# A change to a kernel

A Trainium2 kernel in raw Bass. Each change is traced through the code before it is run; then its result is given, and at the end why.

## The inputs

From the reference program:

~~~python
kernel_name = 'mk_xattn_ffn_d2_seqx_r4_8ab025'
~~~

The reference program's inputs, by name, type and shape:

~~~text
x: float32 [32, 112, 256]
ctx_1024: float32 [32, 375, 256]
L0_xattn_Wq: float32 [256, 1024]
L0_xattn_Wk: float32 [256, 1024]
L0_xattn_Wv: float32 [256, 1024]
L0_xattn_Wo: float32 [1024, 256]
L0_xattn_bo: float32 [256]
L0_ffn_w1: float32 [1024, 256]
L0_ffn_conv_w: float32 [1024, 1, 3]
L0_ffn_conv_b: float32 [1024]
L0_ffn_w2: float32 [256, 1024]
L1_xattn_Wq: float32 [256, 256]
L1_xattn_Wk: float32 [256, 256]
L1_xattn_Wv: float32 [256, 256]
L1_xattn_Wo: float32 [256, 256]
L1_xattn_q_norm_w: float32 [16]
L1_xattn_k_norm_w: float32 [16]
L1_ffn_w1: float32 [1024, 256]
L1_ffn_b1: float32 [1024]
L1_ffn_w2: float32 [256, 1024]
L1_ffn_b2: float32 [256]
~~~

## The kernel

This version passes the check below. Parts that the changes do not touch are left out, as marked.

~~~python
from contextlib import ExitStack
import numpy as np
import concourse.bass as bass
from concourse import mybir
F32 = mybir.dt.float32
F32R = mybir.dt.float32r
BF16 = mybir.dt.bfloat16
ALU = mybir.AluOpType
ACT = mybir.ActivationFunctionType
AX_X = mybir.AxisListType.X
P = 128
ROUND = 12582912.0
WHOLE = 8388608.0
LN_EPS = 1e-5
# ... lines 15 to 21 stand in the diff
        self.sem, self.per = sem, per
        self.base = self.n = 0
        self.round = None
    def begin(self, b):
# ... lines 26 to 30 left out
    def link(self, eng, ins):
        self.n += 1
        ins.then_inc(self.sem, 1)
        done = self.n if self.round is None else self.round * self.per + (self.base + self.n)
        eng.wait_ge(self.sem, done)
def xattn_ffn_kernel(nc, A, x3_dram, out):
    B, T, D = A["x"].shape
    S = A["ctx"].shape[2]
    INNER = A["wq0"].shape[1]
    F = A["f0w1T"].shape[1]
    H = 16
    DH0 = INNER // H
    DH1 = D // H
    DC = D // P
    IC = INNER // P
    FC = F // P
    KT = 3
    SK = S // KT
    SE = S + S % 2
    HT = 4
    assert SK * KT == S and SK <= P and IC == 8 and FC == 8 and DC == 2 and HT * T <= 512
    CH = 4
# ... lines 53 to 55 left out
    assert B * D <= IC * SE + KT * INNER + 3 * KT * D and NCH * DC * CW <= 4 * DC * INNER
    G = H
    PAIRS = H // 2
    HEADS1 = [8 * c + n for c in range(DC) for n in (0, 4, 2, 6, 1, 5, 3, 7)]
    with ExitStack() as ctx:
        def sb(name, shape, dt=F32):
            return ctx.enter_context(nc.sbuf_tensor(name, shape, dt))
        def sem(name):
            return ctx.enter_context(nc.semaphore(name))
        ps = ctx.enter_context(nc.psum_tensor("ps", [P, 4, 512], F32))
        pt = ctx.enter_context(nc.psum_tensor("pt", [P, 2, 512], F32))
        pa = ctx.enter_context(nc.psum_tensor("pa", [P, 2, 512], F32))
        pt_b0, pt_b1 = (pt[:, n, :].bitcast(BF16) for n in range(2))
        pa_b0 = pa[:, 0, :].bitcast(BF16)
        ident = sb("ident", [P, P])
        identb = sb("identb", [P, P], BF16)
        ones = sb("ones", [P, P])
        mask1 = sb("mask1", [P, 4])
        nhalf = sb("nhalf", [P, KT * H])
# ... lines 75 to 115 left out
        prob_first = sb("prob", [T, 4, S])
        prob_rings = [prob_first[:, :, :], f1w_room[0:T, 0:4 * S].rearrange("p (h s) -> p h s", h=4)]
        def prob(p, n):
            return prob_rings[p % 4 // 2][:, 2 * (p % 2) + n, :]
        probT = sb("probT", [SK, 8, KT, T])
# ... lines 121 to 127 left out
        xr = sb("xr", [T, D])
# ... lines 129 to 140 left out
        krs = sb("krs", [SK, 3, KT * H])
        qsq = hr[:, 0:D]
        q1b = sb("q1b", [T, D])
        qrs = sb("qrs", [T, 3, H])
        kT1 = sb("kT1", [P, DC, S])
        v1 = sb("v1", [SK, KT, H // 2, 4, DH1])
        q1 = q0_room[:, IC * T:IC * T + DC * 4 * T].rearrange("p (c m t) -> p c m t", c=DC, m=4)
        nmx = sb("nmx", [T, 2 * H])
        rsum = sb("rsum", [T, 2 * H])
        rinv = sb("rinv", [T, 2 * H])
# ... lines 151 to 160 left out
        outc = flat(probT)[0:T, 0:CH * D].rearrange("p (c d) -> p c d", c=CH)
# ... lines 162 to 168 left out
        hidden_a = [ps[:, 0:2, 0:CW], ps[:, 2:4, 0:CW], pt[:, 0:2, 0:CW]]
# ... lines 170 to 173 left out
        names = (
            "const_in wk0_in wv0_in wkv1_in f0w1_in f0w2_in late_in w_hi w_lo ident_ready zeros_ready "
            "wsum_ready wsum_done w_quant f1w1_in f1w2_in "
            "x_in ctx_in cT_hi cT_lo k0_ready k0_sb v0_ready v0_sb var0 rstd0 xn0_ready xT0_ready xT0_sb "
# ... lines 178 to 184 stand in the diff
        ).split()
# ... lines 186 to 191 stand in the diff
        OPENING, MIDDLE, CLOSING = range(3)
        def pair_of(i, part):
            if part == OPENING:
                return 0, i
            if part == CLOSING:
                return 1, i
# ... lines 198 to 203 stand in the diff
        def _(sp):
            def load_w(dst, src, name):
                sp.dma_start(dst, src).then_inc(s[name], 16)
            def load_ctx(k):
# ... lines 208 to 210 left out
            load_w(ident[:], A["ident"], "ident_ready")
# ... lines 212 to 215 left out
            small = [(mask1, "mask1"), (bo, "bo"), (ropq, "ropq"), (ropk, "ropk"), (nwq, "nwq"),
# ... lines 217 to 253 left out
            sp.wait_ge(s["pv"], at(0, CLOSING, B - 1))
# ... lines 255 to 269 left out
        def _(pe):
# ... lines 271 to 292 left out
            def v0_terms(i, first=0, end=len(TERMS)):
                t, half = i // 2, i % 2
                return exact3(v0_bank(i), lambda l, c: cT[l][:, c, t * SK:(t + 1) * SK],
                              lambda r, c: wv0[r][:, c, half * 512:(half + 1) * 512], first, end)
            def x0_transpose(k):
                pe.wait_ge(s["k0_sb"], k * IC + IC)
                pe.wait_ge(s["xn0_ready"], k + 1)
                for c in range(DC):
                    last = pe.transpose(ps[:, 0, c * T:(c + 1) * T], xn0[:, c * P:(c + 1) * P], ident[0:T, 0:T])
                last.then_inc(s["xT0_ready"], 1)
            def q0_proj(k, g, heads=range(HT)):
                pe.wait_ge(s["v0_sb"], k * 6 + (g + 1))
                pe.wait_ge(s["xT0_sb"], k + 1)
                for j in heads:
# ... lines 307 to 309 left out
                if HT - 1 in heads:
                    last.then_inc(s["q0_ready"], 1)
            def scores(i, part, b):
                layer, p = pair_of(i, part)
                if part != OPENING or i >= 2:
                    pe.wait_ge(s["exped"], at(i - 1, part, b))
                for n in range(2):
                    if layer == 0:
                        r = DH0 * n
                        q, k = q0[r:r + DH0, p, :], kT0[r:r + DH0, p, 0:S]
                    else:
                        h = HEADS1[2 * p + n]
                        r = 64 * (h % 8 // 4)
                        q, k = q1[r:r + 64, h // 8, h % 4, :], kT1[r:r + 64, h // 8, :]
# ... lines 324 to 329 stand in the diff
                        pe.wait_ge(s["pT_odd" if n else "pT_even"], at(i, part, b))
                    for t in range(KT):
                        last = pe.transpose(pt[0:SK, n, t * T:(t + 1) * T],
                                            prob(i, n)[:, t * SK:(t + 1) * SK], ident[0:T, 0:T])
                    last.then_inc(s["pT"], 1)
            def values0(i, part, b):
                p = pair_of(i, part)[1]
                pe.wait_ge(s["pT_even"], at(i + 1, part, b))
                pe.wait_ge(s["pT_odd"], at(i + 1, part, b))
                for t in range(KT):
                    for n in range(2):
                        r = DH0 * n
                        h = 2 * p + n
                        last = pe.matmul(pa[r:r + DH0, p // HT, (p % HT) * T:(p % HT + 1) * T],
                                         v0[0:SK, t, h * DH0:(h + 1) * DH0], probT[:, 2 * (i % 4) + n, t, :],
                                         start=(t == 0), stop=(t == KT - 1))
                last.then_inc(s["pv"], 1)
            def values1(i, part, b):
                p = pair_of(i, part)[1]
                pe.wait_ge(s["pT_even"], at(i + 2, part, b))
                pe.wait_ge(s["pT_odd"], at(i + 2, part, b))
                for t in range(KT):
                    for n in range(4):
                        pair, odd = HEADS1[2 * p + n] // 2, HEADS1[2 * p + n] % 2
                        r = 32 * (pair % 4)
                        vals = v1[:, t, pair, 2 * odd:2 * odd + 2, :].rearrange("p a e -> p (a e)")
                        last = pe.matmul(pa[r:r + 32, 1, (pair // 4) * T:(pair // 4 + 1) * T], vals,
                                         probT[:, (2 * (i % 4) + n) % 8, t, :],
                                         start=(odd == 0 and t == 0), stop=(odd == 1 and t == KT - 1))
                last.then_inc(s["pv"], 2)
            def kv1_proj(b, t):
                exact3(ps[0:SK, t, :], lambda l, c: cT[l][:, c, t * SK:(t + 1) * SK],
# ... lines 362 to 366 left out
                last.then_inc(s["wo1_ready"], 1)
            def wo0_product(b, half):
                pe.wait_ge(s["o_sb"], b * 3 + (half + 1))
                for j in range(HT * half, HT * half + HT):
# ... lines 371 to 397 stand in the diff
                        pe.wait_ge(s["o_sb"], b * 3 + 3)
                    if i >= 3 and i % 2 == 1 and pair_of(i - 3, part)[0] == 0:
                        values0(i - 3, part, b)
                        values0(i - 2, part, b)
                    if i >= 3 and pair_of(i - 3, part) in ((1, 0), (1, 2), (1, 4), (1, 6)):
                        values1(i - 3, part, b)
                    if part != CLOSING and i >= count - 2:
                        k = 0 if part == OPENING else b + 1
                        if i == count - 2:
                            pe.wait_ge(s["exped"], at(count - 1, part, b))
                        kv1_proj(k, i - (count - 2))
                if part != CLOSING:
                    pe.wait_ge(s["exped"], at(count, part, b))
                    kv1_proj(k, 2)
                if part == MIDDLE:
                    wo1_product(b)
                turn(count - 1, part, b)
                if part == CLOSING:
                    values1(PAIRS - 2, part, b)
                    wo1_product(b)
                else:
                    values0(count - 2, part, b)
                    wo0_product(k, 0)
            def rest(b, last_batch):
                values0(G - 1, MIDDLE, b - 1)
                if not last_batch:
                    pe.wait_ge(s["kv1_sb"], b * KT + KT)
# ... lines 425 to 429 left out
                if not last_batch:
# ... lines 431 to 435 left out
                for c in range(DC):
                    last = pe.transpose(pt_b0[:, c * T:(c + 1) * T], xq[:, c * P:(c + 1) * P], identb[0:T, 0:T])
                last.then_inc(s["xqT_ready"], 1)
                pe.wait_ge(s["diag_ready"], b + 1)
                pe.matmul(pa[:, 1, 0:T], ones[0:T, :], diag[:], start=True, stop=True).then_inc(s["rb_ready"], 1)
                if not last_batch:
# ... lines 442 to 454 left out
                for j in range(FC):
                    if j % HT == 0:
                        pe.wait_ge(s["y_ready"], b * 2 + (j // HT + 1))
                    last = pe.transpose(pa[0:T, j // HT, (j % HT) * P:(j % HT + 1) * P], th[:, j, :], ident[:])
                    if j % HT == HT - 1:
                        last.then_inc(s["yT_ready"], 1)
                if not last_batch:
# ... lines 462 to 465 left out
                for j in range(FC):
                    if j % HT == 0:
                        pe.wait_ge(s["hq_ready"], b * 2 + (j // HT + 1))
                    last = pe.transpose((pt_b0, pt_b1)[j // HT][:, (j % HT) * T:(j % HT + 1) * T],
                                        hq[:, j * P:(j + 1) * P], identb[0:T, 0:T])
# ... lines 471 to 473 left out
                for c in range(DC):
                    for t in range(KT):
                        last = pe.transpose(pa[:, c, t * SK:(t + 1) * SK], k1b[:, t, c * P:(c + 1) * P],
                                            ident[0:SK, 0:SK])
                    last.then_inc(s["k1T_ready"], 1)
                for j in range(FC):
                    if j % HT == 0:
                        pe.wait_ge(s["hqT_sb"], b * 2 + (j // HT + 1))
                    last = pe.matmul(pt[0:T, 0, 0:D], hqT[:, j, :], f0w2[:, j, :], start=(j == 0), stop=(j == FC - 1))
                last.then_inc(s["ffn_ready"], 1)
                if not last_batch:
                    pe.wait_ge(s["q0_sb"], b * 2 + 3)
                    scores(0, MIDDLE, b)
                    v0_proj(b + 1, [3])
                pe.wait_ge(s["xn2_ready"], b + 1)
                for c in range(DC):
                    last = pe.transpose(pt[:, 0, c * T:(c + 1) * T], xn[:, c * P:(c + 1) * P], ident[0:T, 0:T])
                last.then_inc(s["xn2T_ready"], 1)
                if not last_batch:
                    q0_proj(b + 1, 1, range(1, HT))
                pe.wait_ge(s["k1T_sb"], b * DC + DC)
                pe.wait_ge(s["xn2T_sb"], b + 1)
                for c in range(DC):
                    last = pe.matmul(pa[0:T, 0, 0:D], xn2T[:, c, :], wq1[:, c, :], start=(c == 0), stop=(c == DC - 1))
                last.then_inc(s["q1_ready"], 1)
                if not last_batch:
                    v0_terms(4, 0, 2)
                    pe.wait_ge(s["v0_sb"], b * 6 + 10)
                    pe.wait_ge(s["q0_sb"], b * 2 + 4)
# ... lines 503 to 509 stand in the diff
                        scores(i, CLOSING, b)
            def weight_sum(n):
                pe.wait_ge(s["wsum_ready"], n + 1)
                pe.matmul(pt[:, 0, n:n + 1], ones[:], wmean[:, n:n + 1], start=True, stop=True)\
# ... lines 514 to 536 left out
            for i in range(AHEAD):
                scores(i, OPENING, 0)
            attention(OPENING, 0)
            pe.wait_ge(s["w_quant"], 2)
            with pe.Fori(0, B - 1) as b:
                rest(b, False)
                attention(MIDDLE, b)
            rest(B - 1, True)
            attention(CLOSING, B - 1)
# ... lines 546 to 556 left out
            pe.transpose(pt[0:1, 0, 0:T], t8[0:T, 0, 0:1], ident[0:T, 0:T]).then_inc(s["g_ready"], 1)
            pe.wait_ge(s["g_used"], 2)
            pe.matmul(pt[:, 1, 0:1], ones[0:1, :], t8[0:1, 1, 0:1], start=True, stop=True).then_inc(s["g_ready"], 1)
# ... lines 560 to 585 left out
            pe.transpose(pt[0:1, 0, 0:P], t8[:, 2, 0:1], ident[:]).then_inc(s["g_ready"], 1)
            pe.wait_ge(s["g_used"], 4)
            pe.matmul(pt[:, 1, 0:1], ones[0:1, :], t8[0:1, 3, 0:1], start=True, stop=True).then_inc(s["g_ready"], 1)
# ... lines 589 to 593 left out
            def second(c, n):
# ... lines 595 to 598 left out
                dst = (pt if n < 2 else pa)[0:T, n % 2, 0:D]
# ... lines 600 to 608 left out
            for n in range(2):
                last = pe.matmul(pa[0:T, n, 0:D], ones[:, 0:T], dg2[:, n, :], start=True, stop=True)
# ... lines 611 to 620 left out
        def _(act):
            def copy(dst, src):
                return act.activation(dst, src, ACT.Copy)
            def ctx_hi(k):
                act.wait_ge(s["ctx_in"], k * 16 + 16)
                copy(cT[0][:, :, 0:S], craw[:]).then_inc(s["cT_hi"], 1)
            def k0_copy(k, pieces):
                for j in pieces:
                    act.wait_ge(s["k0_ready"], k * IC + (j + 1))
                    copy(kT0[:, j, 0:S], ps[:, (j + 1) % 4, 0:S]).then_inc(s["k0_sb"], 1)
            def x0_copy(k):
                act.wait_ge(s["xT0_ready"], k + 1)
                copy(xn0T[:], ps[:, 0, 0:DC * T].rearrange("p (c t) -> p c t", c=DC)).then_inc(s["xT0_sb"], 1)
            def v0_copy(k, pieces):
                for i in pieces:
                    act.wait_ge(s["v0_ready"], k * 6 + (i + 1))
# ... lines 637 to 658 stand in the diff
                copy(k1[:, t, :], ps[0:SK, t, 0:D])
                act.activation(k1a[:, t, :], ps[0:SK, t, 0:D], ACT.Square)
                copy(v1[:, t, :, 0:4:3, :], ps[0:SK, t, D:2 * D].rearrange("p (j o e) -> p j o e", o=2, e=DH1))\
                    .then_inc(s["kv1_sb"], 1)
            def attention(part, b):
                count = G if part == MIDDLE else PAIRS
                k = 0 if part == OPENING else b + 1
                for i in range(count):
                    if part == MIDDLE and i == LEAD + PAIRS + 2:
                        o1_copy(part, b)
                    if part != CLOSING and i == count - 2:
                        act.wait_ge(s["pv"], at(count - HT, part, b))
                        copy(oT[:, 0:HT, :], pa[:, 0, 0:HT * T].rearrange("p (j t) -> p j t", j=HT))\
                            .then_inc(s["o_sb"], 1)
                    if i >= 1:
                        turned(i - 1, part, b)
                    if i + AHEAD < count:
# ... lines 676 to 682 stand in the diff
                turned(count - 1, part, b)
                if part != CLOSING:
                    kv1_copy(k, 2)
# ... lines 686 to 694 stand in the diff
                copy(oT1[:], pa[:, 1, 0:DC * T].rearrange("p (j t) -> p j t", j=DC)).then_inc(s["o_sb"], 1)
            def rest(b, last_batch):
                if not last_batch:
                    ctx_hi(b + 1)
                act.wait_ge(s["pv"], at(G, MIDDLE, b - 1))
                copy(oT[:, HT:IC, :], pa[:, 1, 0:HT * T].rearrange("p (j t) -> p j t", j=HT)).then_inc(s["o_sb"], 1)
                if not last_batch:
                    k0_copy(b + 1, range(0, 4))
                act.wait_ge(s["xqT_ready"], b + 1)
                copy(xqT[:], pt_b0[:, 0:DC * T].rearrange("p (c t) -> p c t", c=DC)).then_inc(s["xqT_sb"], 1)
                act.wait_ge(s["rb_ready"], b + 1)
                copy(rb[:], pa[:, 1, 0:T]).then_inc(s["rb_sb"], 1)
                if not last_batch:
                    k0_copy(b + 1, [4])
                for j in range(FC):
                    if j % HT == 0:
                        act.wait_ge(s["h_sb"], b * 2 + (j // HT + 1))
                    act.activation(z[:, j, :], hp[:, j, 0:T], ACT.Identity, bias=convb[:, j:j + 1],
                                   scale=convw[:, j, 0:1]).then_inc(s["conv0"], 1)
                if not last_batch:
                    k0_copy(b + 1, [5, 6])
                for n in range(2):
                    act.wait_ge(s["conv_ready"], b * 2 + (n + 1))
                    act.activation(th[:, HT * n:HT * n + HT, :], z[:, HT * n:HT * n + HT, :], ACT.Tanh, scale=0.5)\
                        .then_inc(s["tanh_ready"], 1)
                    if n == 0 and not last_batch:
                        k0_copy(b + 1, [7])
                if not last_batch:
# ... lines 723 to 725 left out
                act.activation(hr[:, F // 2:F], pa[0:T, 1, :], ACT.Copy, scale=am[:, 4:5]).then_inc(s["hr_ready"], 1)
                if not last_batch:
                    v0_copy(b + 1, [2])
                for n, bank in enumerate((pt_b0, pt_b1)):
                    act.wait_ge(s["hqT_ready"], b * 2 + (n + 1))
                    copy(hqT[:, HT * n:HT * n + HT, :], bank[:, 0:HT * T].rearrange("p (c t) -> p c t", c=HT))\
                        .then_inc(s["hqT_sb"], 1)
                for c in range(DC):
                    act.wait_ge(s["k1T_ready"], b * DC + (c + 1))
                    copy(kT1[:, c, :], pa[:, c, 0:S]).then_inc(s["k1T_sb"], 1)
                if not last_batch:
                    v0_copy(b + 1, [3])
                act.wait_ge(s["xn2T_ready"], b + 1)
                copy(xn2T[:], pt[:, 0, 0:DC * T].rearrange("p (c t) -> p c t", c=DC)).then_inc(s["xn2T_sb"], 1)
# ... lines 740 to 746 stand in the diff
                    v0_copy(b + 1, [4])
                else:
                    query_copies(b)
                    for i in range(AHEAD):
                        exps(i, CLOSING, b)
            for n, (dst, src, arrived) in enumerate(((wk0, stage[0][:], "wk0_in"), (wv0, stage[1][:], "wv0_in"))):
                act.wait_ge(s[arrived], 16)
                copy(flat(dst[0], F32R), src).then_inc(s["w_hi"], 1)
# ... lines 755 to 760 left out
            copy(flat(wkv1[0], F32R), stage[0][:, 0:DC * 2 * D]).then_inc(s["w_hi"], 1)
# ... lines 762 to 765 left out
            for i in range(AHEAD):
                exps(i, OPENING, 0)
            attention(OPENING, 0)
            with act.Fori(0, B - 1) as b:
                rest(b, False)
                attention(MIDDLE, b)
            rest(B - 1, True)
            attention(CLOSING, B - 1)
            for n, w in enumerate((f1w1, f1w2)):
                for c in range(DC):
                    act.wait_ge(s["wT_ready"], 2 * n + c + 1)
                    src = ps[:, 2 * n + c, :].bitcast(BF16)
                    if n == 0:
                        copy(w[:, c, :], src).then_inc(s["wT_sb"], 1)
                    else:
                        copy(w[:, :, c * P:(c + 1) * P], src.rearrange("p (f d) -> p f d", f=FC))\
                            .then_inc(s["wT_sb"], 1)
            def centre(c):
                for n in range(CH):
                    row = x3_all[:, bass.ds(c * CH + n, 1), :].rearrange("p a d -> p (a d)")
                    act.activation(x3n[:, n, :], row, ACT.Relu,
                                   bias=row_scale[:, 1, bass.ds(c * CH + n, 1)],
                                   scale=row_scale[:, 0, bass.ds(c * CH + n, 1)]).then_inc(s["xn3_ready"], 1)
# ... lines 789 to 805 left out
            def relu(c, i):
# ... lines 807 to 810 left out
                for f in range(2):
                    n = 2 * i + f
                    act.activation(hrel[u % 4][:, f, :], hidden_b[u % 2][:, f, :], ACT.Relu,
                                   bias=t8[:, 5, n:n + 1], scale=t8[:, 4, n:n + 1]).then_inc(s["hB_relu"], 1)
# ... lines 815 to 817 left out
            copy(row2[:], pa[0:T, 0:2, 0:D]).then_inc(s["row_sb"], 1)
# ... lines 819 to 822 left out
        def _(dve):
            step = Steps(s["dve_steps"], DVE_STEPS)
            def link(ins):
                step.link(dve, ins)
# ... lines 827 to 831 left out
            def carry_wait():
                dve.tensor_copy(am[:, 7:8], nhalf[0:T, 0:1])
# ... lines 834 to 838 left out
                dve.wait_ge(s[f"rstd{n}"], k + 1)
                return dve.tensor_scalar(dst, src, st[:, n, 0:1], st[:, n, 2:3], ALU.subtract, ALU.mult)
            def centre(dst, src, n, k):
                dve.wait_ge(s[f"var{n}"], k + 1)
# ... lines 843 to 865 stand in the diff
                g = layer * H + 2 * p
# ... lines 867 to 880 stand in the diff
                                  AX_X, ALU.add).then_inc(s["k1_sq"], 1)
            def quantise(dst, src, tmp, b):
                link(dve.tensor_reduce(am[:, 0:1], src, AX_X, ALU.max, apply_absolute_value=True))
                dve.wait_ge(s["rstd1"], b + 1)
# ... lines 885 to 889 left out
            def ternary(n, part):
# ... lines 891 to 895 left out
                elif part == 1:
                    dve.wait_ge(s["wsum_done"], n + 1)
                    link(dve.tensor_scalar(wmean[:, m:m + 1], pt[:, 0, n:n + 1], 1.0 / (F * D), 1e-5, ALU.mult,
# ... lines 899 to 922 left out
            def attention(part, b):
                count = G if part == MIDDLE else PAIRS
                k = 0 if part == OPENING else b + 1
                for i in range(count):
                    if part == OPENING and i in (2, 4, 6):
                        ternary(1, i // 2 + 1)
# ... lines 929 to 941 stand in the diff
                turned(count - 1, part, b)
                if part != CLOSING:
                    k1_squares(k, 2)
                    dve.wait_ge(s["k1_sq"], k * KT + KT)
                    dve.tensor_scalar(krs[:, 1, :], krs[:, 0, :], 1.0 / DH1, RMS_EPS, ALU.mult, ALU.add)\
                        .then_inc(s["k1_var"], 1)
                if part == MIDDLE:
                    for n in range(5):
                        x3_step(n, b)
            def scales(n, part):
# ... lines 952 to 959 left out
                elif part == 1:
                    link(dve.tensor_tensor(by_row, by_row, t8[:, 8, 0:rows].unsqueeze(2).to_broadcast([P, rows, width]),
# ... lines 962 to 964 left out
            def rest(b, last_batch):
                if not last_batch:
# ... lines 967 to 975 left out
                dve.tensor_tensor(x1[:], pa[0:T, 0, 0:D], xbo[:], ALU.add).then_inc(s["x1_ready"], 1)
# ... lines 977 to 979 left out
                quantise(xq[:], xn[:], xr[:], b).then_inc(s["xq_ready"], 1)
                link(dve.tensor_scalar(am[:, 2:3], am[:, 0:1], wmean[0:T, 2:3], 1.0 / 127.0, ALU.mult, ALU.mult))
                dve.tensor_scalar(diag[:], ident[0:T, 0:T], am[:, 2:3], None, ALU.mult).then_inc(s["diag_ready"], 1)
                if not last_batch:
# ... lines 984 to 986 left out
                for n in range(2):
                    dve.wait_ge(s["h_ready"], b * 2 + (n + 1))
                    dve.tensor_tensor(hp[:, HT * n:HT * n + HT, 1:T + 1],
                                      pt[:, n, 0:HT * T].rearrange("p (j t) -> p j t", j=HT),
                                      rb[:].unsqueeze(1).to_broadcast([P, HT, T]), ALU.mult).then_inc(s["h_sb"], 1)
                dve.wait_ge(s["h_sb"], b * 2 + 2)
                for n in range(2):
                    for tap in (1, 2):
                        for j in range(HT * n, HT * n + HT):
                            if tap == 1:
                                dve.wait_ge(s["conv0"], b * FC + (j + 1))
                            ins = dve.scalar_tensor_tensor(z[:, j, :], hp[:, j, tap:tap + T], convw[:, j, tap:tap + 1],
                                                           z[:, j, :], ALU.mult, ALU.add)
                        if tap == 1:
                            link(ins)
                        else:
                            ins.then_inc(s["conv_ready"], 1)
                for n in range(2):
                    dve.wait_ge(s["tanh_ready"], b * 2 + (n + 1))
                    half = slice(HT * n * T, (HT * n + HT) * T)
                    dve.scalar_tensor_tensor(flat(th)[:, half], flat(th)[:, half], 1.0, flat(z)[:, half], ALU.add,
                                             ALU.mult).then_inc(s["y_ready"], 1)
                for n, m in ((0, 3), (1, 6)):
                    dve.wait_ge(s["yT_ready"], b * 2 + (n + 1))
                    ins = dve.tensor_reduce(am[:, m:m + 1], pa[0:T, n, :], AX_X, ALU.max, apply_absolute_value=True)
                    if n == 0:
                        link(ins)
                        ins = dve.tensor_scalar(am[:, m:m + 1], am[:, m:m + 1], 2 * A8_EPS, None, ALU.max)
                link(ins)
# ... lines 1016 to 1018 left out
                lo, hi = slice(0, F // 2), slice(F // 2, F)
                link(dve.tensor_scalar(hr[:, lo], pa[0:T, 0, :], am[:, 4:5], ROUND, ALU.mult, ALU.add))
# ... lines 1021 to 1024 left out
                if not last_batch:
# ... lines 1026 to 1029 left out
                dve.scalar_tensor_tensor(x2[:], pt[0:T, 0, 0:D], am[:, 5:6], x1[:], ALU.mult, ALU.add)\
# ... lines 1031 to 1033 left out
                dve.wait_ge(s["var2"], b + 1)
                dve.tensor_scalar(xn[:], x2[:], st[:, 2, 0:1], None, ALU.subtract).then_inc(s["xn2_ready"], 1)
                if not last_batch:
                    row_max(0, MIDDLE, b)
# ... lines 1038 to 1043 stand in the diff
                                         pa[0:T, 0, 0:D].rearrange("p (h e) -> p h e", h=H), st[:, 2, 2:3],
                                         ropq[:, 0:1, :].to_broadcast([T, H, DH1]), ALU.mult, ALU.mult)
                q = pa[0:T, 0, 0:D].rearrange("p (h o e) -> p h o e", h=H, o=2)
                sin = ropq[:, 1:2, :].rearrange("p a (o e) -> p a o e", o=2)
                link(dve.tensor_tensor(xr[:].rearrange("p (h o e) -> p h o e", h=H, o=2), q[:, :, ::-1, :],
# ... lines 1049 to 1060 stand in the diff
            dve.memset(ones[:], 1.0)
            dve.memset(cT[0][:].bitcast(F32), 0.0)
            dve.memset(cT[1][:].bitcast(F32), 0.0)
            dve.memset(hp[:], 0.0)
            dve.memset(x3[:], 0.0).then_inc(s["x3_out"], 16)
            dve.memset(xr[:], 0.0).then_inc(s["x3_ready"], 1)
# ... lines 1067 to 1072 left out
            dve.memset(rsum[:], 0.0).then_inc(s["o3_sum"], 2)
            dve.memset(v1[:], 0.0)
            dve.memset(nhalf[:], -0.5).then_inc(s["zeros_ready"], 1)
# ... lines 1076 to 1084 left out
            link(dve.tensor_copy(identb[:], ident[:]))
            dve.wait_ge(s["const_in"], 144)
            for rope, w in ((ropq[:].unsqueeze(1), nwq), (ropk[:], nwk)):
                n, k = rope.shape[0], rope.shape[1]
                link(dve.tensor_tensor(rope, rope, w[:].unsqueeze(1).to_broadcast([n, k, 2, DH1]), ALU.mult))
# ... lines 1090 to 1100 left out
            for i in range(AHEAD):
                row_max(i, OPENING, 0)
            row_sum(0, OPENING, 0)
            attention(OPENING, 0)
# ... lines 1105 to 1198 left out
            def scale_out(c, n):
# ... lines 1200 to 1202 left out
                dve.tensor_tensor(scaled[:, 2 * n:2 * n + 2, :], (pt, pa)[n][0:T, :, 0:D],
                                  row2[:, 0:1, :].to_broadcast([T, 2, D]), ALU.mult).then_inc(s["o3_scaled"], 1)
# ... lines 1205 to 1222 left out
        def _(pool):
            step = Steps(s["pool_steps"], POOL_STEPS)
            def inverse_root(n, k):
                pool.wait_ge(s[f"var{n}"], k + 1)
                step.link(pool, pool.tensor_tensor(st[:, n, 2:3], st[:, n, 1:2], lneps[0:T, :], ALU.add))
                pool.tensor_tensor(st[:, n, 2:3], st[:, n, 2:3], nhalf[0:T, 0:1], ALU.pow).then_inc(s[f"rstd{n}"], 1)
# ... lines 1229 to 1235 left out
            def attention(part, b, first, end):
                for i in range(first, end):
                    layer, p = pair_of(i, part)
                    pool.wait_ge(s["recip"], at(i + 1, part, b))
                    for n in range(2):
                        g = layer * H + 2 * p + n
                        pool.tensor_tensor(prob(i, n), prob(i, n), rinv[:, g:g + 1].to_broadcast([T, S]),
                                           ALU.mult).then_inc(s["normed"], 1)
            def rest(b, last_batch):
                step.begin(b)
                def heads(t, e=slice(None)):
                    return t.rearrange("p (h e) -> p h e", e=DH1)[:, :, e]
                lo, hi = slice(0, DH1 // 2), slice(DH1 // 2, DH1)
                for t in range(KT):
                    if t == KT - 1 and not last_batch:
                        ctx_lo(b + 1)
                    pool.wait_ge(s["k1_sq"], b * KT + (t + 1))
                    pool.tensor_tensor(heads(k1b[:, t, :]), heads(k1[:, t, :]),
                                       ropk[:, t, 0:1, :].to_broadcast([SK, H, DH1]), ALU.mult)
                    for e, o in ((lo, hi), (hi, lo)):
                        ins = pool.tensor_tensor(heads(k1a[:, t, :], e), heads(k1[:, t, :], o),
                                                 ropk[:, t, 1:2, e].to_broadcast([SK, H, DH1 // 2]), ALU.mult)
                    step.link(pool, ins)
                    pool.tensor_tensor(k1b[:, t, :], k1b[:, t, :], k1a[:, t, :], ALU.add)
                if not last_batch:
# ... lines 1261 to 1263 left out
                step.link(pool, pool.tensor_tensor(krs[:, 2, :], krs[:, 1, :], nhalf[0:SK, :], ALU.pow))
                pool.wait_ge(s["y_ready"], b * 2 + 2)
                keys = k1b.rearrange("p k (h e) -> p (k h) e", e=DH1)
                pool.tensor_tensor(keys, keys, krs[:, 2, :].unsqueeze(2).to_broadcast([SK, KT * H, DH1]), ALU.mult)\
                    .then_inc(s["k1_rope"], 1)
                if not last_batch:
                    pool.wait_ge(s["x1_ready"], b + 1)
                    add_bias(b + 1)
                if last_batch:
                    pool.wait_ge(s["dve_end"], 1)
# ... lines 1274 to 1300 stand in the diff
            pool.wait_ge(s["const_in"], 144)
            add_bias(0)
            attention(OPENING, 0, 0, PAIRS)
            with pool.Fori(0, B - 1) as b:
# ... lines 1305 to 1308 left out
            pool.tensor_tensor(mr[:, B - 1:B, 1], mr[:, B - 1:B, 1], nhalf[0:T, 0:1], ALU.pow).then_inc(s["rstd3"], 1)
# ... lines 1310 to 1313 left out
            with pool.Fori(0, NCH) as c:
                for n in range(2):
                    half = slice(2 * n, 2 * n + 2)
                    pool.wait_ge(s["o3_sum"], c * 2 + (n + 1))
                    pool.tensor_tensor(x3n[:, half, :], x3_all[:, bass.ds(c * CH + 2 * n, 2), :],
                                       row2[:, 1:2, :].to_broadcast([T, 2, D]), ALU.add).then_inc(s["x3b_ready"], 1)
# ... lines 1320 to 1322 left out
                    pool.tensor_tensor(outc[:, half, :], scaled[:, half, :], x3n[:, half, :], ALU.add)\
                        .then_inc(s["o3_sum"], 1)
def _rope_table(theta, positions, width):
# ... lines 1326 to 1328 left out
    cos, sin = np.cos(ang).astype(f), np.sin(ang).astype(f)
    return np.stack([np.concatenate([cos, cos], -1), np.concatenate([-sin, sin], -1)], 1)
def kernel(x, ctx_1024, L0_xattn_Wq, L0_xattn_Wk, L0_xattn_Wv, L0_xattn_Wo, L0_xattn_bo, L0_ffn_w1, L0_ffn_conv_w,
# ... lines 1332 to 1335 left out
    B, T, D = x.shape
    S = ctx_1024.shape[1]
    F = L0_ffn_w1.shape[0]
    H, KT = 16, 3
    DH0, DH1 = L0_xattn_Wq.shape[1] // H, D // H
# ... lines 1341 to 1344 left out
        both = np.stack([w, np.concatenate([w[DH1 // 2:], w[:DH1 // 2]])])
# ... lines 1346 to 1375 left out
~~~

## The check

Each version is built for the chip and then run in the instruction-level simulator with its race detector on. The run must end, and the outputs must be finite and agree with the reference within bounds. A version can fail by a data race, a semaphore race, a deadlock, NaN or inf, wrong values, a read of memory that it has not written, or a refusal by the build. The simulator fills memory that was never written with NaN and refuses most reads of bytes that still belong to an earlier tile.

## Change 1, to the kernel above

~~~diff
--- before.py
+++ after.py
@@ -15,7 +15,7 @@
 RMS_EPS = 1e-6
 A8_EPS = 1e-5
 U8_EPS = 1e-8
-DVE_STEPS = 30
+DVE_STEPS = 22
 POOL_STEPS = 7
 class Steps:
     def __init__(self, sem, per):
@@ -178,7 +178,7 @@
             "q0_ready q0_sb xbo_ready scores maxed exped recip normed pT pT_even pT_odd pv o_sb wo_ready x1_ready "
             "var1 rstd1 xq_ready diag_ready xqT_ready rb_ready xqT_sb rb_sb kv1_ready kv1_sb h_ready h_sb conv0 "
             "conv_ready tanh_ready y_ready yT_ready am_ready hr_ready hq_ready hqT_ready hqT_sb ffn_ready x2_ready "
-            "var2 rstd2 xn2_ready xn2T_ready xn2T_sb q1_ready q1_sq q1_var q1_rstd q1_rope q1T_ready q1_sb q1_sb_act "
+            "var2 rstd2 xn2_ready xn2T_ready xn2T_sb q1_ready q1_sq q1_var q1_rstd q1_rope q1_norm q1T_ready q1_sb q1_sb_act "
             "k1_sq k1_var k1_rope k1T_ready k1T_sb wo1_ready x3_ready x3_out dve_steps pool_steps "
             "dve_end wT_ready wT_sb rstd3 g_ready g_used x3_in x3_last scales3 xn3_ready xq3_ready xq3T_ready xq3T_sb hA_ready "
             "hA_max row_ready row_sb hB_ready hB_relu hB_q o3_ready o3_scaled x3b_ready o3_sum o3_low o3_high"
@@ -186,6 +186,7 @@
         s = {n: sem(n) for n in names}
         block = ctx.enter_context(nc.Block())
         AHEAD = 2
+        ROWS = ((0, 64), (64, T))
         LEAD = 4
         def v0_bank(i):
             return (ps[0:SK, 1, :], ps[0:SK, 2, :], ps[0:SK, 3, :], ps[0:SK, 3, :], pt[0:SK, 1, :], pa[0:SK, 0, :])[i]
@@ -198,6 +199,8 @@
             if i < LEAD:
                 return 0, i
             return (1, i - LEAD) if i < LEAD + PAIRS else (0, i - PAIRS)
+        def by_rows(i, part):
+            return i % 2 == 1 and i + 1 + AHEAD < (G if part == MIDDLE else PAIRS)
         def at(i, part, b):
             return i if part == OPENING else b * G + (PAIRS + i)
         @block.sync
@@ -324,6 +327,20 @@
                     last = pe.matmul(ps[0:T, 2 * (i % 2) + n, 0:S], q, k, start=True, stop=True)
                 last.then_inc(s["scores"], 1)
             def turn(i, part, b):
+                if by_rows(i, part):
+                    pe.wait_ge(s["pT_even"], at(i, part, b))
+                    pe.wait_ge(s["pT_odd"], at(i, part, b))
+                    pe.wait_ge(s["normed"], 2 * at(i, part, b) + 2)
+                    pe.matmul(pt[:, 0, 511:512], identb[0:64, :], identb[0:64, 0:1], start=True, stop=True)
+                    for n in range(2):
+                        for t in range(KT):
+                            for bank, (r, e) in enumerate(ROWS):
+                                col = (n * KT + t) * (e - r)
+                                last = pe.transpose(pt[0:SK, bank, col:col + e - r],
+                                                    prob(i, n)[r:e, t * SK:(t + 1) * SK], ident[r:e, r:e])
+                                if n == 1 and t == KT - 1:
+                                    last.then_inc(s["pT"], 1)
+                    return
                 for n in range(2):
                     pe.wait_ge(s["normed"], 2 * at(i, part, b) + n + 1)
                     if part != OPENING or i >= 1:
@@ -371,27 +388,30 @@
                     last = pe.matmul(pa[0:T, 0, 0:D], oT[:, j, :], wo0[:, j, :], start=(j == 0), stop=(j == IC - 1))
                 if half == 1:
                     last.then_inc(s["wo_ready"], 1)
-            def query_turn(b):
-                pe.wait_ge(s["q1_rope"], b + 1)
-                for c in range(DC):
-                    last = pe.transpose((pt[:, 0], pa[:, 1])[c][:, 0:T], q1b[:, c * P:(c + 1) * P], ident[0:T, 0:T])
-                last.then_inc(s["q1T_ready"], 1)
+            def query_turn(b, c):
+                pe.wait_ge(s["q1_norm"], b * DC + (c + 1))
+                pe.transpose(pa[:, 1, c * T:(c + 1) * T], q1b[:, c * P:(c + 1) * P], ident[0:T, 0:T])\
+                    .then_inc(s["q1T_ready"], 1)
             def attention(part, b):
                 count = G if part == MIDDLE else PAIRS
                 for i in range(count):
+                    if part == MIDDLE and pair_of(i + AHEAD, part) == (1, 0):
+                        pe.wait_ge(s["q1_sb"], b + 1)
                     if part != OPENING and pair_of(i + AHEAD, part) == (1, HT):
                         pe.wait_ge(s["q1_sb_act"], b + 1)
                     if i + AHEAD < count:
                         scores(i + AHEAD, part, b)
                     if part == MIDDLE and i == 0:
-                        query_turn(b)
+                        pe.wait_ge(s["q1_rope"], b + 1)
                         pe.wait_ge(s["q1_sq"], b + 1)
                         v0_proj(b + 1, [5])
+                        query_turn(b, 0)
                     if part == MIDDLE and i == 1:
-                        pe.wait_ge(s["q1_sb"], b + 1)
                         pe.wait_ge(s["v0_sb"], b * 6 + 11)
                     if i >= 1:
                         turn(i - 1, part, b)
+                    if part == MIDDLE and i == 3:
+                        query_turn(b, 1)
                     if part == MIDDLE and i == 3:
                         pe.wait_ge(s["v0_sb"], b * 6 + 12)
                     if part == MIDDLE and pair_of(i - 3, part) == (0, HT):
@@ -503,7 +523,8 @@
                     scores(1, MIDDLE, b)
                     v0_terms(4, 2).then_inc(s["v0_ready"], 1)
                 else:
-                    query_turn(b)
+                    for c in range(DC):
+                        query_turn(b, c)
                     pe.wait_ge(s["x3_ready"], b + 1)
                     pe.wait_ge(s["q1_sb"], b + 1)
                     for i in range(AHEAD):
@@ -637,22 +658,24 @@
                     copy(v0[0:SK, i // 2, (i % 2) * 512:(i % 2 + 1) * 512], v0_bank(i))\
                         .then_inc(s["v0_sb"], 1)
             def turned(i, part, b):
-                act.wait_ge(s["pT"], 2 * at(i, part, b) + 1)
-                copy(probT[:, 2 * (i % 4), :, :], pt[0:SK, 0, 0:KT * T].rearrange("p (k t) -> p k t", k=KT))\
-                    .then_inc(s["pT_even"], 1)
+                if by_rows(i, part):
+                    act.wait_ge(s["pT"], 2 * at(i, part, b) + 2)
+                    copy(probT[:, 2 * (i % 4):2 * (i % 4) + 2, :, 0:64],
+                         pt[0:SK, 0, 0:2 * KT * 64].rearrange("p (n k t) -> p n k t", n=2, k=KT))\
+                        .then_inc(s["pT_even"], 1)
+                else:
+                    act.wait_ge(s["pT"], 2 * at(i, part, b) + 1)
+                    copy(probT[:, 2 * (i % 4), :, :], pt[0:SK, 0, 0:KT * T].rearrange("p (k t) -> p k t", k=KT))\
+                        .then_inc(s["pT_even"], 1)
             def exps(i, part, b):
                 layer, p = pair_of(i, part)
                 act.wait_ge(s["maxed"], at(i + 1, part, b))
-                if layer == 1 and p % 2 == 0:
-                    act.wait_ge(s["q1_rstd"], b * 4 + (p // 2 + 1))
                 if part != OPENING or i >= 4:
                     act.wait_ge(s["pT"], 2 * at(i - 3, part, b))
                 for n in range(2):
                     g = layer * H + 2 * p + n
-                    h = HEADS1[2 * p + n]
-                    scale = 1.0 if layer == 0 else qrs[:, 2, h:h + 1]
                     ins = act.activation(prob(i, n), ps[0:T, 2 * (i % 2) + n, 0:S], ACT.Exp, bias=nmx[:, g:g + 1],
-                                         scale=scale, accum_out=rsum[:, g:g + 1])
+                                         accum_out=rsum[:, g:g + 1])
                 ins.then_inc(s["exped"], 1)
             def kv1_copy(b, t):
                 act.wait_ge(s["kv1_ready"], b * KT + (t + 1))
@@ -676,7 +699,7 @@
                         exps(i + AHEAD, part, b)
                         if part == MIDDLE and i == 0:
                             v0_copy(b + 1, [5])
-                        if part == MIDDLE and i == 2:
+                        if part == MIDDLE and i == 3:
                             query_copies(b)
                     elif part != CLOSING:
                         kv1_copy(k, i - (count - 2))
@@ -686,9 +709,9 @@
                 else:
                     o1_copy(part, b)
             def query_copies(b):
-                act.wait_ge(s["q1T_ready"], b + 1)
+                act.wait_ge(s["q1T_ready"], b * DC + DC)
                 for m in range(4):
-                    ins = act.activation(q1[:, 1, m, :], pa[:, 1, 0:T], ACT.Copy, scale=mask1[:, m:m + 1])
+                    ins = act.activation(q1[:, 1, m, :], pa[:, 1, T:2 * T], ACT.Copy, scale=mask1[:, m:m + 1])
                 ins.then_inc(s["q1_sb_act"], 1)
             def o1_copy(part, b):
                 act.wait_ge(s["pv"], at(PAIRS + (LEAD if part == MIDDLE else 0), part, b))
@@ -740,7 +763,7 @@
                 if not last_batch:
                     exps(0, MIDDLE, b)
                 act.wait_ge(s["q1_ready"], b + 1)
-                act.wait_ge(s["q1_rope"], b + 1)
+                act.wait_ge(s["rstd2"], b + 1)
                 act.activation(qsq, pa[0:T, 0, 0:D], ACT.Square, scale=st[:, 2, 2:3]).then_inc(s["q1_sq"], 1)
                 if not last_batch:
                     exps(1, MIDDLE, b)
@@ -843,23 +866,20 @@
                 link(dve.tensor_scalar(dst, src, st[:, n, 0:1], None, ALU.subtract))
             def turned(i, part, b):
                 dve.wait_ge(s["pT"], 2 * at(i, part, b) + 2)
-                dve.tensor_copy(probT[:, 2 * (i % 4) + 1, :, :],
-                                pt[0:SK, 1, 0:KT * T].rearrange("p (k t) -> p k t", k=KT))\
-                    .then_inc(s["pT_odd"], 1)
+                if by_rows(i, part):
+                    dve.tensor_copy(probT[:, 2 * (i % 4):2 * (i % 4) + 2, :, 64:T],
+                                    pt[0:SK, 1, 0:2 * KT * (T - 64)].rearrange("p (n k t) -> p n k t", n=2, k=KT))\
+                        .then_inc(s["pT_odd"], 1)
+                else:
+                    dve.tensor_copy(probT[:, 2 * (i % 4) + 1, :, :],
+                                    pt[0:SK, 1, 0:KT * T].rearrange("p (k t) -> p k t", k=KT))\
+                        .then_inc(s["pT_odd"], 1)
             def row_max(i, part, b):
                 layer, p = pair_of(i, part)
                 g = layer * H + 2 * p
                 dve.wait_ge(s["scores"], at(i + 1, part, b))
                 top = dve.tensor_reduce(nmx[:, g:g + 2], ps[0:T, 2 * (i % 2):2 * (i % 2) + 2, 0:S], AX_X, ALU.max,
                                         negate=True)
-                if layer == 1:
-                    link(top)
-                    if p % 2 == 0:
-                        dve.wait_ge(s["q1_rstd"], b * 4 + (p // 2 + 1))
-                    for n in range(2):
-                        h = HEADS1[2 * p + n]
-                        top = dve.tensor_scalar(nmx[:, g + n:g + n + 1], nmx[:, g + n:g + n + 1], qrs[:, 2, h:h + 1],
-                                                None, ALU.mult)
                 top.then_inc(s["maxed"], 1)
             def row_sum(i, part, b):
                 layer, p = pair_of(i, part)
@@ -867,14 +887,20 @@
                 dve.wait_ge(s["exped"], at(i + 1, part, b))
                 dve.reciprocal(rinv[:, g:g + 2], rsum[:, g:g + 2]).then_inc(s["recip"], 1)
             def query_masks(b):
-                dve.wait_ge(s["q1T_ready"], b + 1)
-                dve.tensor_tensor(q1[:, 0, :, :], pt[:, 0, 0:T].unsqueeze(1).to_broadcast([P, 4, T]),
+                dve.wait_ge(s["q1T_ready"], b * DC + 1)
+                dve.tensor_tensor(q1[:, 0, :, :], pa[:, 1, 0:T].unsqueeze(1).to_broadcast([P, 4, T]),
                                   mask1[:].unsqueeze(2).to_broadcast([P, 4, T]), ALU.mult).then_inc(s["q1_sb"], 1)
             def query_squares(b):
                 dve.wait_ge(s["q1_sq"], b + 1)
                 link(dve.tensor_reduce(qrs[:, 0, :], qsq.rearrange("p (h e) -> p h e", e=DH1), AX_X, ALU.add))
                 dve.tensor_scalar(qrs[:, 1, :], qrs[:, 0, :], 1.0 / DH1, RMS_EPS, ALU.mult, ALU.add)\
                     .then_inc(s["q1_var"], 1)
+            def query_scale(b, c):
+                dve.wait_ge(s["q1_rope"], b + 1)
+                dve.wait_ge(s["q1_rstd"], b * DC + (c + 1))
+                half = q1b[:, c * P:(c + 1) * P].rearrange("p (h e) -> p h e", e=DH1)
+                dve.tensor_tensor(half, half, qrs[:, 2, 8 * c:8 * c + 8].unsqueeze(2).to_broadcast([T, 8, DH1]),
+                                  ALU.mult).then_inc(s["q1_norm"], 1)
             def k1_squares(b, t):
                 dve.wait_ge(s["kv1_sb"], b * KT + (t + 1))
                 dve.tensor_reduce(krs[:, 0, t * H:(t + 1) * H], k1a[:, t, :].rearrange("p (h e) -> p h e", e=DH1),
@@ -929,13 +955,15 @@
                     if i + AHEAD < count:
                         row_max(i + AHEAD, part, b)
                     if part == MIDDLE and i == 0:
-                        query_masks(b)
+                        query_scale(b, 0)
                     if i + 1 < count:
                         row_sum(i + 1, part, b)
                     if part == MIDDLE and i == 0:
-                        query_squares(b)
+                        query_masks(b)
                     if i >= 1:
                         turned(i - 1, part, b)
+                    if part == MIDDLE and i == 1:
+                        query_scale(b, 1)
                 if part != CLOSING:
                     k1_squares(k, 0)
                     k1_squares(k, 1)
@@ -1038,6 +1066,8 @@
                     q0_copy(b + 1, 1)
                 else:
                     scales(1, 1)
+                if not last_batch:
+                    row_sum(0, MIDDLE, b)
                 dve.wait_ge(s["q1_ready"], b + 1)
                 dve.wait_ge(s["rstd2"], b + 1)
                 dve.scalar_tensor_tensor(q1b[:].rearrange("p (h e) -> p h e", h=H),
@@ -1049,12 +1079,13 @@
                                        sin.to_broadcast([T, H, 2, DH1 // 2]), ALU.mult))
                 dve.scalar_tensor_tensor(q1b[:], xr[:], st[:, 2, 2:3], q1b[:], ALU.mult, ALU.add)\
                     .then_inc(s["q1_rope"], 1)
-                if not last_batch:
-                    row_sum(0, MIDDLE, b)
+                query_squares(b)
+                if not last_batch:
                     row_max(1, MIDDLE, b)
                 else:
+                    for c in range(DC):
+                        query_scale(b, c)
                     query_masks(b)
-                    query_squares(b)
                     for i in range(AHEAD):
                         row_max(i, CLOSING, b)
                     row_sum(0, CLOSING, b)
@@ -1274,27 +1305,17 @@
                     pool.tensor_tensor(mr[:, 0:B - 1, 1], mr[:, 0:B - 1, 1], nhalf[0:T, 0:B - 1], ALU.pow)\
                         .then_inc(s["rstd3"], 1)
                 inverse_root(2, b)
-                if not last_batch:
-                    attention(MIDDLE, b, 0, 2)
+                part = CLOSING if last_batch else MIDDLE
+                def query_root(c):
+                    heads = slice(8 * c, 8 * c + 8)
+                    pool.tensor_tensor(qrs[:, 2, heads], qrs[:, 1, heads], nhalf[0:T, 0:8], ALU.pow)\
+                        .then_inc(s["q1_rstd"], 1)
+                if not last_batch:
+                    attention(part, b, 0, 1)
                 pool.wait_ge(s["q1_var"], b + 1)
-                def query_root(n):
-                    part = slice(8 * (n // 2) + n % 2, 8 * (n // 2) + 8, 2)
-                    pool.tensor_tensor(qrs[:, 2, part], qrs[:, 1, part], nhalf[0:T, 0:4], ALU.pow)\
-                        .then_inc(s["q1_rstd"], 1)
-                part = CLOSING if last_batch else MIDDLE
-                if part == MIDDLE:
-                    for n in range(4):
-                        query_root(n)
-                        attention(part, b, n + 2, n + 3)
-                    attention(part, b, 6, G)
-                else:
-                    query_root(0)
-                    query_root(1)
-                    attention(part, b, 0, 2)
-                    query_root(2)
-                    attention(part, b, 2, 3)
-                    query_root(3)
-                    attention(part, b, 3, PAIRS)
+                query_root(0)
+                query_root(1)
+                attention(part, b, 0 if last_batch else 1, PAIRS if last_batch else G)
             pool.wait_ge(s["zeros_ready"], 1)
             ctx_lo(0)
             inverse_root(0, 0)
~~~

### Trace

1. The diff in order.
- `DVE_STEPS` goes from 30 to 22.
- Semaphore `q1_norm` is new, as are `ROWS` and `by_rows`.
- PE `turn`: odd pairs are split into rows 0:64 (pt bank 0) and 64:T (pt bank 1), after a dummy matmul into pt bank 0 column 511.
- PE `query_turn(b, c)`: both halves now go to `pa[:, 1]`, with one `q1T_ready` increment each.
- PE attention and the closing `rest` get moved waits and calls.
- ACT: `turned` by rows, `exps` without `qrs` scale, `query_copies` from `pa[:, 1, T:2T]`, and the Square waits on `rstd2` instead of `q1_rope`.
- DVE: `turned` by rows, `row_max` without scaling, `query_masks` from pa bank 1, new `query_scale`, `row_sum(0)` earlier.
- Pool: two `query_root` calls of eight heads, and attention split at 1.

2. Is 22 the right step count? The removed link is the `link(top)` for layer 1, once per pair. A MIDDLE round has pairs i = 4..11 in layer 1, so 8 links go: 30 - 8 = 22. No other link changes number; `query_squares` keeps its one. Consistent.

3. Which pairs go by rows? MIDDLE: odd i with i + 3 < 16, so 1, 3, 5, 7, 9, 11. OPENING and CLOSING: 1 and 3. PE, ACT and DVE call the same predicate. The turn makes 2 x 3 x 2 = 12 transposes, and `pT` rises by one on the last of each bank, 2 in all. Both readers wait for `2 * at + 2`. The next pair's first wait is `2 * at(i+1) + 1`, still one past that. Counts hold.

4. Layout: bank 0 column is (n*3 + t)*64, ending at 384. ACT reads `0:2*KT*64` as (n k t). Bank 1 uses width T-64, and DVE reads the same form. They write `probT` columns 0:64 and 64:T of slots 2*(i%4) and the one after. Together these cover all T columns. The dummy at column 511 lies outside both.

5. Can a split turn overwrite something still being read? It waits `pT_even` and `pT_odd` at `at(i)`, so both copies of pair i-1 are done. For `probT`, turn(i) follows `values0` or `values1` of pair i-4 on PE: turn(5) is in trip 6, and values0(1) ran in trip 3. Matmuls complete in program order, so the `pT` increment covers those reads. The value readers wait on both `pT_even` and `pT_odd`, so it does not matter which engine wrote which half.

6. Do the two row tiles meet in one bank? Rows 0:64 write only bank 0 and rows 64:T only bank 1. Operands start at partition 64 in both `prob` and `ident`, which is a legal row-tile start. The dummy uses rows 0:64 and bank 0. `identb` is written on DVE under a link before any `recip`; Pool's `normed` follows `recip`, and PE waits on `normed` before the dummy. This part is clean.

7. Pool and DVE around q1: `query_squares` writes `qrs[:, 1]` and raises `q1_var`. Pool waits for it, then raises `q1_rstd` twice (b*2+1, b*2+2). `query_scale(b, c)` waits b*2 + c + 1 and also `q1_rope`. Heads 8c..8c+7 match columns c*P..(c+1)*P with DH1 = 16. Scaling q before the scores replaces scaling maxima and exponents, which is the same arithmetic.

8. Deadlock in MIDDLE? Trip 0: PE scores(2) needs only exps(0). DVE runs row_max(2), then query_scale(0). PE turns c=0, and DVE masks it. Trip 1: DVE query_scale(1). PE trip 2 waits `q1_sb`, raised in DVE trip 0. PE trip 3 turns c=1, ACT trip 3 copies it, and PE trip 6 waits `q1_sb_act`. Pool's `attention(part, b, 0, 1)` needs `recip` from row_sum(0), now issued before the q1 work. No cycle.

9. pa bank 1 in MIDDLE: the c=0 turn comes after PE's `k1T_sb` wait. The c=1 turn comes after the trip-2 wait on `q1_sb`, so DVE has left the bank. values1(4) in trip 7 comes after the trip-6 wait on `q1_sb_act`. Each access is ordered.

10. The same bank in the last `rest`. PE runs `for c in range(DC): query_turn(b, c)`, both halves into `pa[:, 1, ...]`, with no wait on `q1_sb` between them. DVE runs query_scale(0), query_scale(1), then `query_masks`, which waits only for `q1T_ready >= b * DC + 1`, met by c=0. The second `q1_norm` releases PE's c=1 transpose just as DVE moves to the mask. TensorE writes columns T:2T while VectorE reads 0:T of the same bank and partitions, and nothing orders them. The Trainium skill's PSUM page says a different address in the same bank and quadrant still collides. The old code put c=0 in pt bank 0, c=1 in pa bank 1, and incremented after both.

11. ACT `query_copies` in the same place waits `b * DC + DC` and reads pa bank 1, unordered with DVE's `query_masks` read of that bank. This is a second collision at that spot.

12. The Square: ACT reads `pa[0:T, 0, 0:D]` after `q1_ready` and now `rstd2`. DVE waits on the same two semaphores and reads the same range in the `q1b` multiply and the rotated product. The removed `q1_rope` wait was what put ACT after DVE's reads. Data needs only `st[:, 2, 2:3]`, so the value is right, but ScalarE and VectorE now read one bank in the same window. The skill's PSUM page counts reads against reads as a collision. This occurs in every batch, first in the first `rest`. In MIDDLE, exps(0) may delay ACT, but DVE's row_sum(0) also waits for that `exped`, so they start close together.

13. PE's next write to pa bank 0, v0_proj [5], waits both `q1_rope` and `q1_sq`, so only the two readers are exposed there.

14. Weighing: counts, layouts, arithmetic and progress hold. The unordered bank sharing does not. Step 12 is met first if read against read is counted. Step 10, a PE write against a DVE read in one bank, follows in the last batch in any case. The forecast is a PSUM bank conflict, reported as a race; the remaining doubt is whether accesses to disjoint or read-only bytes in one bank are reported.

Verdict before the run: it fails with a data race (chance of passing: 21 in 100).

### Result

The version failed with a data race.

~~~text
PsumBankConflict: PSUM bank conflict (core 0): DVE READ(pa) and the earlier Activation READ(pa) both use PSUM bank 6, partitions 0-31, and nothing orders them: the earlier instruction is Activation instruction #89 and engine DVE is only synchronized with Activation instructions through #88.
Prior Instruction I-2493 : ACT Activation wait:S[rstd2]>=R[Activation_tmp_2371] out=[dt.float32@hr_set:[[1024, 112], [1, 256]]] in=[dt.float32@pa_set:[[1024, 112], [1, 256]], 0, dt.float32@st_set+18:[[32, 112], [1, 1]], 0] func=ActivationFunctionType.Square  update:S[q1_sq]++1
Current Instruction I-3379 : DVE TensorScalarPtr wait:S[rstd2]>=R[DVE_tmp_3209] out=[dt.float32@q1b_set:[[256, 112], [1, 256]]] in=[dt.float32@pa_set:[[1024, 112], [1, 256]], dt.float32@st_set+18:[[32, 112], [1, 1]], dt.float32@ropq_set:[[32, 112], [0, 16], [1, 16]]] op0=AluOpType.mult reverse0=False op1=AluOpType.mult reverse1=False apply_transpose=False is_tensor_scalar_addr=False is_scalar_tensor_tensor=True is_tensor_tensor_scan=False negate_second_output=False 
~~~

## Trying a fix

Step 12 found it: prior I-2493, Activation instruction #89, is the Square; current I-3379 is DVE's `q1b` multiply. Both wait on `rstd2`, share bank 6, and DVE knows Activation only through #88. Steps 10 and 11 found the same slip in the last `rest`, mended here too.

~~~diff
--- before.py
+++ after.py
@@ -524,8 +524,8 @@
                     v0_terms(4, 2).then_inc(s["v0_ready"], 1)
                 else:
-                    for c in range(DC):
-                        query_turn(b, c)
+                    query_turn(b, 0)
+                    pe.wait_ge(s["q1_sb"], b + 1)
+                    query_turn(b, 1)
                     pe.wait_ge(s["x3_ready"], b + 1)
-                    pe.wait_ge(s["q1_sb"], b + 1)
                     for i in range(AHEAD):
                         scores(i, CLOSING, b)
@@ -764,5 +764,5 @@
                     exps(0, MIDDLE, b)
                 act.wait_ge(s["q1_ready"], b + 1)
-                act.wait_ge(s["rstd2"], b + 1)
+                act.wait_ge(s["q1_rope"], b + 1)
                 act.activation(qsq, pa[0:T, 0, 0:D], ACT.Square, scale=st[:, 2, 2:3]).then_inc(s["q1_sq"], 1)
                 if not last_batch:
~~~

The Square now follows both DVE reads of `pa` bank 0, and `query_squares` still waits for `q1_sq` only after `q1_rope`, so no cycle arises. In the last batch the `q1_sb` wait puts the second transpose, and through it ACT's copies, after DVE's mask. That mask needs only the first transpose. No count changes. The remaining risk is a fault in the row-split turns or in left-out lines that the first stop hid. Chance of passing: 85 in 100.

The patched version passed the check.

The pass confirms that, with both edits in, no bank conflict is reported. It does not separate them: the `query_turn` hunk was never run alone, and the patched version was not run on a chip. The patch cures the fault by a real order. It gives up the earlier Square: `q1_rope` also holds it behind the second write of `q1b`, which reads no `pa`. The rest of the change stays.

## Why change 1 failed

The rule comes from the Trainium skill's PSUM page and from the message: two engines on one bank and quadrant must be ordered, reads against reads included. In the kernel before the change, DVE raised `q1_rope` after both of its reads of `pa`, so ACT's wait on it placed the Square last.

A chip would be harmed if the reads overlap: that page gives `PSUM_COLLISION` and mostly wrong data for colliding ScalarE and VectorE reads. This overlap itself was not run on a chip.

The trace in hindsight. The forecast was right. Step 12 decided it. The message settles the doubt in step 14 about whether reads against reads are reported. Step 10's second fault, in the last `rest`, was not run to a message. The patched version does not have it: PE waits for `q1_sb` between `query_turn(b, 0)` and `query_turn(b, 1)`. The same wait cures step 11, since the second `q1T_ready` increment now follows the mask read. The step counts agree: 30 less 8 is 22, and the patch leaves them alone.

To carry over. When a wait is swapped for an earlier semaphore because the data allows it, check which PSUM accesses by another engine the old wait also kept apart: on trn2 two engines that access one bank and quadrant need an order, whether they read or write.
